# A change to a kernel

A Trainium2 kernel in raw Bass. Each change is traced through the code before it is run; then its result is given, and at the end why.

## The inputs

From the reference program:

~~~python
kernel_name = 'mk_seq_postln_d2_jaxref_r8_128fe3'
~~~

The reference program's inputs, by name, type and shape:

~~~text
L0_attn_x: float32 [16, 256, 128]
L0_attn_Wqkv: float32 [128, 384]
L0_attn_Wproj: float32 [128, 128]
L0_attn_bproj: float32 [128]
L0_attn_q_scale: float32 [8]
L0_attn_k_scale: float32 [8]
L0_ffn_gate_w: float32 [16, 128]
L0_ffn_w1: float32 [16, 128, 512]
L0_ffn_w2: float32 [16, 512, 128]
L1_attn_Wq: float32 [128, 128]
L1_attn_Wk: float32 [128, 128]
L1_attn_Wv: float32 [128, 1024]
L1_attn_Wo: float32 [1024, 128]
L1_ffn_cn_w1: float32 [128, 128]
L1_ffn_cn_b1: float32 [128]
L1_ffn_cn_w2: float32 [128, 64]
L1_ffn_cn_b2: float32 [64]
L1_ffn_cn_w3: float32 [64, 32]
L1_ffn_cn_b3: float32 [32]
L1_ffn_cn_w4: float32 [32, 1]
L1_ffn_cn_b4: float32 [1]
L1_ffn_gc_w1: float32 [128, 64]
L1_ffn_gc_b1: float32 [64]
L1_ffn_gc_w2: float32 [64, 32]
L1_ffn_gc_b2: float32 [32]
L1_ffn_gc_w3: float32 [32, 1]
L1_ffn_gc_b3: float32 [1]
L1_ffn_adaptive_range: float32 [1]
~~~

## The kernel

This version passes the check below. Parts that the changes do not touch are left out, as marked.

~~~python
from contextlib import ExitStack
import concourse.bass as bass
from concourse import mybir
FP32 = mybir.dt.float32
BF16 = mybir.dt.bfloat16
I32 = mybir.dt.int32
U32 = mybir.dt.uint32
ALU = mybir.AluOpType
ACT = mybir.ActivationFunctionType
AX = mybir.AxisListType
P = 128
B, N, C = 16, 256, 128
NB = N // P
T = B * N
H, HD = 16, 8
DV = 64
PAIRS = H // 2
QUADS = H // 4
EPS_LN = 1e-5
EPS_RMS = 1e-8
SCALE = HD ** -0.5
E, FF = 16, 512
CAP = int(1.25 * T / E)
CAP += CAP % 2
SLOTS = E * CAP
FC = FF // P
class Steps:
    def __init__(self, eng, sem, per_batch):
        self.eng, self.sem, self.per_batch = eng, sem, per_batch
# ... lines 30 to 32 left out
    def did(self, ins):
        ins.then_inc(self.sem, 1)
        self.n += 1
    def wait(self):
        self.eng.wait_ge(self.sem, self.base + self.n)
    def end(self):
        assert self.n == self.per_batch, (self.n, self.per_batch)
def at_least(eng, sem, value):
    if not isinstance(value, int) or value > 0:
        eng.wait_ge(sem, value)
# ... lines 43 to 57 left out
def real(b):
    return not isinstance(b, int) or 0 <= b < B
def unrolled(step, ahead, behind):
    for b in range(-ahead, B + behind):
        step(b, b // 2, b % 2)
Q_PARTS = (0, 1, 2, 0, 1, 0)
K_PARTS = (0, 0, 0, 1, 1, 2)
SLOT_LOADS = 2 * len(Q_PARTS)
RINGS = 3
P_RING = 4
# ... lines 68 to 74 left out
GUESS = float(0x5F3759DF)
def constants(nc, k, gate_w, q_scale, k_scale):
    with ExitStack() as ctx:
        sb = lambda name, shape, dt: ctx.enter_context(nc.sbuf_tensor(name, shape, dt))
        sem = lambda name: ctx.enter_context(nc.semaphore(name))
# ... lines 80 to 85 left out
        gps = ctx.enter_context(nc.psum_tensor("gate_ps", [P, E], FP32))
        filled, cut, loaded = sem("filled"), sem("cut"), sem("loaded")
# ... lines 88 to 143 left out
def l0_layer(nc, k, x, Wqkv, Wproj, bproj, w1, w2, x1_d, disp_d):
    SC = 4 * N
    CHUNKS = QUADS * NB
    RING = 4
    VW = 2 * HD
    VQ = 8 * VW + VW
    G2 = NB * H * 2
    def v_first(j):
        return VQ * j - VW * (j % 2)
    with ExitStack() as ctx:
        sb = lambda name, shape, dt: ctx.enter_context(nc.sbuf_tensor("l0_" + name, shape, dt))
        pb = lambda name, shape, dt: ctx.enter_context(nc.psum_tensor("l0_" + name, shape, dt))
        sem = lambda name: ctx.enter_context(nc.semaphore("l0_" + name))
        two = range(2)
# ... lines 158 to 176 left out
        o_sb = sb("o_sb", [P, 2 * N], FP32)
        rden = sb("rden", [P, NB * H], FP32)
        att = sb("att", [P, NB * C], FP32)
        attT = sb("attT", [P, N], FP32)
# ... lines 181 to 221 left out
        NORM, SPLIT, ATT, LN, POW, GATE, RANK = 17 + 2 * NB, 2, 2, 1 + 2 * NB + NB, 2, 6, 14
        CONTEXT_AT, GATES_AT = 1, 4
        STATS = 1 + 2 * NB
        V_OUT = NB
        W_IN = 16 * (1 + 2 * 4)
        ring_full = lambda b: (b // RINGS + 1) * 16 * SLOT_LOADS
        def rows(dram, b):
            return dram[b * N:(b + 1) * N, :].rearrange("(j p) c -> p j c", p=P)
# ... lines 230 to 241 left out
            def step(b, hb, p):
                o = 1 - p
                if real(b + 3):
                    at_least(sp, xT_ps, b + 2)
                    sp.dma_start(xin[o][:, :, :], rows(x, b + 3)).then_inc(x_in[o], 16)
                if real(b):
                    if real(b - 2):
                        sp.wait_ge(ln_step, (b - 2) * LN + 1)
                    sp.dma_start(xr[p][:, :, :], rows(x, b)).then_inc(xr_in[p], 16)
                early_loads(b)
                if real(b + 2):
                    i = (b + 2) % RINGS
                    if b + 2 < RINGS:
                        sp.wait_ge(cleared, 2 * RINGS)
                    else:
                        sp.wait_ge(scores_ps, (b + 3 - RINGS) * CHUNKS)
                    sp.wait_ge(hi_sb, b + 3)
                    load_slots(sp, 0, parts[p], q_ring[i], k_ring[i], stacks_in[i])
                    sp.wait_ge(split_step, (b + 3) * SPLIT)
                    load_slots(sp, 1, parts[p], q_ring[i], k_ring[i], stacks_in[i])
                    sp.wait_ge(lo_sb, b + 3)
                    load_slots(sp, 2, parts[p], q_ring[i], k_ring[i], stacks_in[i])
                if real(b - 1):
                    sp.wait_ge(ln_step, b * LN)
                    sp.dma_start(rows(x1_d, b - 1), x1[o][:, :, :]).then_inc(x1_out[o], 16)
# ... lines 267 to 285 left out
            def context(b, p, c):
                j, kb = divmod(c, NB)
                t, u = divmod(j, 2)
                if c == 0:
                    if b == 0:
                        pe.wait_ge(v_ones, 4)
                    at_least(pe, o_out, b)
                    pe.wait_ge(v_sb, (b + 1) * V_OUT)
                pe.wait_ge(probs_sb, b * CHUNKS + c + 1)
                for g in range(4):
                    f = v_first(j) + 32 * g
                    last = pe.matmul(ps_o[32 * g:32 * g + 32, t * N:(t + 1) * N], vpad[p][:, kb, f:f + 32],
                                     probs[c % RING][:, g * N:(g + 1) * N],
                                     start=u == 0 and kb == 0, stop=u == 1 and kb == NB - 1)
                last.then_inc(pv_done, 1)
# ... lines 301 to 395 left out
            def step(b, hb, p):
                o = 1 - p
                for c in range(CHUNKS):
                    if c == 0 and real(b + 2):
                        act.wait_ge(xT_ps, b + 3)
                        at_least(act, v_ps, b + 1)
                        act.activation(xT[p][:, :], ps_a[0][:, 0:N], ACT.Copy).then_inc(xT_sb, 1)
                    if c == 0 and real(b - 1):
                        act.wait_ge(pv_done, b * CHUNKS)
                        at_least(act, oT_ps, b - 1)
                        act.activation(o_sb[:, :], ps_o[:, :], ACT.Copy).then_inc(o_out, 1)
                    if c == 1 and real(b + 2):
                        act.wait_ge(qk_ps, b + 3)
                        if real(b + 1):
                            act.wait_ge(norm_step, (b + 1) * NORM + 1)
                        for j in range(NB):
                            act.activation(sq[:, j, :], ps_a[j][:, 0:2 * C], ACT.Square).then_inc(sq_sb, 1)
                    if c == CONTEXT_AT + 1 and real(b - 1):
                        act.wait_ge(attT_ps, b)
                        at_least(act, proj_ps, b - 1)
                        act.activation(attT[:, :], ps_b[:, 0:N], ACT.Copy).then_inc(attT_sb, 1)
                    if c == GATES_AT and real(b - 2):
                        act.wait_ge(x1T_ps, b - 1)
                        at_least(act, logit_ps, b - 2)
                        act.activation(x1T[:, :], ps_b[:, 0:N], ACT.Copy).then_inc(x1T_sb, 1)
                    if c == 6 and real(b + 2):
                        act.wait_ge(qkT_ps, b + 3)
                        if real(b):
                            act.wait_ge(stacks_in[b % RINGS], ring_full(b))
                        act.activation(parts[p][:, 0, :], ps_a[0][:, :], ACT.Copy).then_inc(hi_sb, 1)
                    if c < CHUNKS - 1 and real(b):
                        exponentials(b, c + 1)
                    if c == CHUNKS - 1 and real(b + 1):
                        exponentials(b + 1, 0)
                    if c == CHUNKS - 1 and real(b - 2):
                        act.wait_ge(gate_step, (b - 2) * GATE + 2)
                        if real(b - 3):
                            act.wait_ge(rank_step, (b - 2) * RANK)
                        act.activation(ex[:, :, :], below[:, :, :], ACT.Exp).then_inc(exp_sb, 1)
                    if c == CHUNKS - 1 and real(b + 1):
                        if b == -1:
                            act.wait_ge(v_ones, 4)
                        act.wait_ge(v_ps, b + 2)
                        at_least(act, pv_done, b * CHUNKS)
                        for j in range(NB):
                            dst = vpad[o][:, j, :].rearrange("p (q g w) -> p q g w", q=QUADS, w=VW)
                            act.activation(dst[:, :, 0:8:2, 0:HD],
                                           ps_a[1][:, j * C:(j + 1) * C].rearrange("p (q g w) -> p q g w", q=QUADS, w=HD),
                                           ACT.Copy).then_inc(v_sb, 1)
            unrolled(step, 2, 2)
        @block.vector
        def _(dve):
# ... lines 448 to 540 left out
            def step(b, hb, p):
                o = 1 - p
                if real(b - 1):
                    s = attn.batch(b - 1)
                    dve.wait_ge(oT_ps, b)
                    ctxs = ps_b[:, :].rearrange("p (n w) -> p n w", w=VW)
                    s.did(dve.reciprocal(rden[:, :], ctxs[:, :, HD]))
                    s.wait()
                    at_least(dve, attT_ps, b - 1)
                    s.did(dve.tensor_tensor(att[:, :].rearrange("p (n w) -> p n w", w=HD), ctxs[:, :, 0:HD],
                                            over(rden[:, :], HD), ALU.mult))
                    s.end()
                if real(b + 2):
# ... lines 554 to 624 left out
            def step(b, hb, p):
                o = 1 - p
                if real(b):
                    if b == 0:
                        pool.wait_ge(w_in, W_IN)
                    pool.wait_ge(xr_in[p], (hb + 1) * 16)
                    pool.tensor_tensor(xr[p][:, :, :], xr[p][:, :, :],
                                       b_proj[:, :].unsqueeze(1).broadcast_to([P, NB, C]), ALU.add).then_inc(xr_step, 1)
                if real(b - 1):
                    at_least(pool, ln_step, (b - 1) * LN + STATS)
                    pool.tensor_scalar(veps[:, :], mv[:, :, 1], EPS_LN, None, ALU.add).then_inc(pow_step, 1)
                    pool.wait_ge(pow_step, (b - 1) * POW + 1)
                    pool.tensor_tensor(rstd[:, :], veps[:, :], k["minus_half"][:, 0:NB], ALU.pow).then_inc(pow_step, 1)
                if real(b + 2):
                    pool.wait_ge(split_step, (b + 3) * SPLIT)
                    pool.tensor_tensor(parts[p][:, 2, :], rest[:, :], parts[p][:, 1, :], ALU.subtract).then_inc(lo_sb, 1)
                if real(b - 2):
                    if b == 2:
                        pool.wait_ge(disp_zero, 16 * (SLOTS // (5 * P)))
                    at_least(pool, rank_step, (b - 1) * RANK)
                    for j in range(NB):
                        pool.indirect_dma_start(out=disp_d, out_offset=bass.IndirectOffsetOnAxis(ap=sidx[p][:, j:j + 1], axis=0),
                                                in_=x1[p][:, j, :], in_offset=None).then_inc(sent[p], 16)
# ... lines 648 to 664 left out
def load_second_layer(pool, k, a, cleared, loaded):
    load = lambda dst, src: pool.dma_start(dst, src).then_inc(loaded, 16)
    column, repeated = (lambda v: v.unsqueeze(1)), (lambda v: v[None, :].broadcast_to([P, 1]))
    (w1, w2, w3, w4), (b1, b2, b3, b4) = k["cn_w"], k["cn_b"]
# ... lines 669 to 699 left out
def experts(nc, k, a, disp_d, eout_d):
    TILES = [(t, min(P, CAP - t)) for t in range(0, CAP, P)]
    FULL = CAP // P
    with ExitStack() as ctx:
        sb = lambda name, shape, dt: ctx.enter_context(nc.sbuf_tensor("ex_" + name, shape, dt))
        pb = lambda name, shape, dt: ctx.enter_context(nc.psum_tensor("ex_" + name, shape, dt))
        sem = lambda name: ctx.enter_context(nc.semaphore("ex_" + name))
        two = range(2)
# ... lines 708 to 719 left out
        W = len(w1_sb)
        w1, w2 = a["L0_ffn_w1"], a["L0_ffn_w2"]
        real = lambda e: not isinstance(e, int) or 0 <= e < E
        def expert(dram, e):
            return dram[e] if isinstance(e, int) else dram[bass.ds(e, 1)].rearrange("a b c -> (a b) c")
# ... lines 725 to 729 left out
        LOADS = 16 * len(list(tiles(disp_d, 0, xe[0])))
# ... lines 731 to 733 left out
            def step(e, he, q):
                p = q % 2
                if real(e + 3):
                    wait_apart(sp, k, (xeT_ps, e + 2))
                    for dram, sbuf in tiles(disp_d, e + 3, xe[1 - p]):
                        sp.dma_start(sbuf, dram).then_inc(xe_in[1 - p], 16)
                if real(e):
                    wait_apart(sp, k, (y_sb, (e + 1) * len(ye_parts)))
                    for dram, sbuf in tiles(eout_d, e, ye[p]):
                        sp.dma_start(dram, sbuf).then_inc(ye_out[p], 16)
                if real(e) and real(e + W):
                    wait_apart(sp, k, (y_ps, e + 1))
                    sp.dma_start(w1_sb[q][:, :], expert(w1, e + W)).then_inc(w_in[q], 16)
                    sp.dma_start(w2_sb[q][:, :, :], expert(w2, e + W).rearrange("(f p) c -> p f c", p=P)).then_inc(w_in[q], 16)
# ... lines 748 to 752 left out
            def step(e, he, q):
                p, o = q % 2, 1 - q % 2
                half = lambda d: (he * W + q + d) // 2 if isinstance(he, int) else he * (W // 2) + (q + d) // 2
                if real(e + 1):
                    qn = (q + 1) % W
                    pe.wait_ge(w_in[qn], ((he + (q + 1) // W) + 1) * 32)
                    pe.wait_ge(xeT_sb, e + 2)
                    for f in range(FC):
                        if f % 2 == 0:
                            at_least(pe, h_sb, (e + 1) * 2 - 1 + f // 2)
                        last = pe.matmul(ps_h[f // 2][:, f % 2, 0:CAP], w1_sb[qn][:, f * P:(f + 1) * P], xeT[o][:, :],
                                         start=True, stop=True)
                        if f % 2:
                            last.then_inc(h_ps, 1)
                if real(e + 2):
                    pe.wait_ge(xe_in[p], (half(2) + 1) * LOADS)
                    at_least(pe, xeT_sb, e + 2)
                    for t, n in TILES:
                        last = pe.transpose(ps_x[:, t:t + n], xe[p][0:n, t // P, :], k["ident"][0:n, 0:n])
                    last.then_inc(xeT_ps, 1)
                if real(e):
                    pe.wait_ge(h_sb, (e + 1) * 2)
                    at_least(pe, y_sb, (e - 1) * len(ye_parts))
                    for t, n in TILES:
                        for f in range(FC):
                            last = pe.matmul(ps_y[p][0:n, t // P * C:(t // P + 1) * C], hT[p][:, f, t:t + n],
                                             w2_sb[q][:, f, :], start=f == 0, stop=f == FC - 1)
                    last.then_inc(y_ps, 1)
            pipelined(pe, step, 2, 0, E, W, first=2)
        @block.scalar
        def _(act):
            def step(e, he, q):
                o = 1 - q % 2
                if real(e + 1):
                    for i in two:
                        act.wait_ge(h_ps, (e + 1) * 2 + i + 1)
                        at_least(act, y_ps, e)
                        act.activation(hT[o][:, 2 * i:2 * i + 2, :], ps_h[i][:, :, 0:CAP], ACT.Gelu_apprx_tanh).then_inc(h_sb, 1)
            pipelined(act, step, 2, 0, E, W, first=1)
# ... lines 792 to 800 left out
            def step(e, he, q):
                p = q % 2
                half = lambda d: (he * W + q + d) // 2 if isinstance(he, int) else he * (W // 2) + (q + d) // 2
                if real(e + 2):
                    dve.wait_ge(xeT_ps, e + 3)
                    at_least(dve, h_ps, (e + 1) * 2)
                    dve.tensor_copy(xeT[p][:, :], ps_x[:, 0:CAP]).then_inc(xeT_sb, 1)
                if real(e):
                    dve.wait_ge(y_ps, e + 1)
                    at_least(dve, ye_out[p], LOADS * half(0))
                    for r, c in ye_parts:
                        dve.tensor_copy(ye[p][r, c, :], ps_y[p][r, c.start * C:c.stop * C].rearrange("p (t c) -> p t c", c=C))\
                           .then_inc(y_sb, 1)
            pipelined(dve, step, 2, 0, E, W, first=2)
def l1_layer(nc, k, rden_d, x1_d, eout_d):
    PRE = 8
    with ExitStack() as ctx:
        sb = lambda name, shape, dt: ctx.enter_context(nc.sbuf_tensor("l1_" + name, shape, dt))
        pb = lambda name, shape, dt: ctx.enter_context(nc.psum_tensor("l1_" + name, shape, dt))
        sem = lambda name: ctx.enter_context(nc.semaphore("l1_" + name))
        two = range(2)
        w_qk_in, w_v, w_o, sums = k["w_qk_in"], k["w_v"], k["w_o"], k["sums"]
        w_qk = sb("w_qk", [P, 2 * C], FP32)
        index = sb("index", [P, NB], U32)
        eg = [sb(f"eg{i}", [P, NB, C], FP32) for i in two]
        xa = [sb(f"xa{i}", [P, NB, C], FP32) for i in two]
        y2 = sb("y2", [P, NB, C], FP32)
        x2 = [sb(f"x2_{i}", [P, NB, C], FP32) for i in range(X2_RING)]
        xT = [sb(f"xT{i}", [P, N], FP32) for i in two]
        stats2, stats3 = sb("stats2", [P, NB, 6], FP32), sb("stats3", [P, NB, 6], FP32)
        mv2, mv3 = sb("mv2", [P, NB, 2], FP32), sb("mv3", [P, NB, 2], FP32)
        veps2, veps3 = sb("veps2", [P, NB], FP32), sb("veps3", [P, NB], FP32)
        rstd2, rstd3 = sb("rstd2", [P, NB], FP32), sb("rstd3", [P, NB], FP32)
        parts = [sb(f"parts{i}", [P, 3, 2 * N], BF16) for i in two]
        rest = sb("rest", [P, 2 * N], FP32)
        q_ring, k_ring = k["q_ring"], k["k_ring"]
        values = [sb(f"values{i}", [P, NB, H * DV], FP32) for i in two]
        neg_max = sb("neg_max", [P, 3, 2, 2, 4], BF16)
        max_rows = [sb(f"max_rows{i}", [8, N], BF16) for i in two]
        probs = [sb(f"probs{i}", [P, 2, 2 * N], FP32) for i in range(P_RING)]
        ctxs = [sb(f"ctx{i}", [P, PAIRS, N], FP32) for i in two]
        rden = sb("rden", [P, N], FP32)
        rrep = sb("rrep", [P, 2, QUADS, N], FP32)
        y3 = sb("y3", [P, NB, C], FP32)
        by_key = pb("by_key", [P, 2, 512], FP32)
        by_query = pb("by_query", [P, 2, 512], FP32)
        ps_c = pb("ps_c", [P, 2, N], FP32)
        ps_v = pb("ps_v", [P, 512], FP32)
        ps_d = pb("ps_d", [P, 512], FP32)
        ps_m = pb("ps_m", [P, 512], FP32)
        w_turned = sem("w_turned")
        index_set, fetched, xa_in = sem("index_set"), [sem(f"fetched{i}") for i in two], [sem(f"xa_in{i}") for i in two]
        x2_step, pow2, pow3, x3_step = (sem(n) for n in ("x2_step", "pow2", "pow3", "x3_step"))
        xT_ps, xT_sb, qk_ps, hi_sb, split_step, lo_sb = (sem(n) for n in ("xT_ps", "xT_sb", "qk_ps", "hi_sb", "split_step", "lo_sb"))
        stacks_in = [sem(f"stacks_in{i}") for i in range(RINGS)]
        v_ps, v_sb = sem("v_ps"), sem("v_sb")
        query_ps, max_done, combined, rows_ps, rows_sb = (sem(n) for n in ("query_ps", "max_done", "combined", "rows_ps", "rows_sb"))
        rows_in = [sem(f"rows_in{i}") for i in two]
        key_ps, p_sb, masked, ctx_ps, ctx_sb, sum_ps = (sem(n) for n in ("key_ps", "p_sb", "masked", "ctx_ps", "ctx_sb", "sum_ps"))
        rden_sb, rden_out, rrep_in, divided, wo_ps = (sem(n) for n in ("rden_sb", "rden_out", "rrep_in", "divided", "wo_ps"))
        block = ctx.enter_context(nc.Block())
        turned = ps_m[0:8, :].bitcast(BF16)[:, 0:N]
        X2, X3, SPLIT, POW, V_OUT = 4 * NB, 1 + 3 * NB, 2, 2, 2 * NB
        ring_full = lambda b: (b // RINGS + 1) * 16 * SLOT_LOADS
        def rows(dram, b):
            return dram[b * N:(b + 1) * N, :].rearrange("(j p) c -> p j c", p=P)
        def steps(step):
            for b in range(-4, B + 2):
                step(b)
        @block.sync
        def _(sp):
            def rows_to_stack(b, half):
                sp.wait_ge(rows_sb, b * 2 + half + 1)
                for u in two:
                    row = 64 * u + 63
                    sp.dma_start(q_ring[b % RINGS][row:row + 1, 4 * half:4 * half + 4, :],
                                 max_rows[half][4 * u:4 * u + 4, :]).then_inc(rows_in[half], 16)
            def step(b):
                if real(b - 1):
                    sp.wait_ge(rden_sb, b)
                    sp.dma_start(rden_d, rden[:, :]).then_inc(rden_out, 16)
                    sp.wait_ge(rden_out, b * 16)
                    at_least(sp, divided, (b - 1) * QUADS)
                    src = rden_d.rearrange("(u e r) n -> u e r n", u=2, e=2)
                    for u in two:
                        sp.dma_start(rrep[u * DV:(u + 1) * DV, :, :, :],
                                     src[u, :, 0:QUADS, :].unsqueeze(0).broadcast_to([DV, 2, QUADS, N])).then_inc(rrep_in, 16)
                if real(b + 4):
                    at_least(sp, x2_step, (b + 2) * X2 + NB)
                    sp.dma_start(xa[b % 2][:, :, :], rows(x1_d, b + 4)).then_inc(xa_in[b % 2], 16)
                if real(b + 2):
                    i = (b + 2) % RINGS
                    at_least(sp, key_ps, (b + 3 - RINGS) * PRE)
                    sp.wait_ge(hi_sb, b + 3)
                    load_slots(sp, 0, parts[b % 2], q_ring[i], k_ring[i], stacks_in[i])
                    sp.wait_ge(split_step, (b + 3) * SPLIT)
                    load_slots(sp, 1, parts[b % 2], q_ring[i], k_ring[i], stacks_in[i])
                    sp.wait_ge(lo_sb, b + 3)
                    load_slots(sp, 2, parts[b % 2], q_ring[i], k_ring[i], stacks_in[i])
                if real(b + 1):
                    rows_to_stack(b + 1, 0)
                    rows_to_stack(b + 1, 1)
            steps(step)
        @block.tensor
        def _(pe):
            ident, ident_bf = k["ident"], k["ident_bf"]
            pe.wait_ge(w_turned, 1)
            def x_by_channel(b):
                if real(b):
                    pe.wait_ge(x2_step, (b + 1) * X2)
                    at_least(pe, rows_sb, b * 2 - 2)
                    for j in range(NB):
                        last = pe.transpose(ps_m[:, j * P:(j + 1) * P], x2[b % X2_RING][:, j, :], ident[:, :])
                    last.then_inc(xT_ps, 1)
            def queries_keys(b):
                if real(b):
                    pe.wait_ge(xT_sb, b + 1)
                    for s in two:
                        last = pe.matmul(ps_m[:, s * N:(s + 1) * N], w_qk[:, s * C:(s + 1) * C], xT[b % 2][:, :],
                                         start=True, stop=True)
                    last.then_inc(qk_ps, 1)
            def values_of(b, n):
                if real(b):
                    j, half = divmod(n, 2)
                    if n == 0:
                        at_least(pe, x3_step, (b - 3) * X3 + 1)
                    else:
                        pe.wait_ge(v_sb, b * V_OUT + n)
                    pe.matmul(ps_v[:, :], xT[b % 2][:, j * P:(j + 1) * P],
                              w_v[:, half * 512:(half + 1) * 512], start=True, stop=True).then_inc(v_ps, 1)
            def scores_by_query(b, c):
                if real(b):
                    i = b % RINGS
                    if c == 0:
                        pe.wait_ge(stacks_in[i], ring_full(b))
                    at_least(pe, max_done, b * PRE + c)
                    for u in two:
                        r = slice(64 * u, 64 * u + 64)
                        pe.matmul(by_query[0:64, u, P:3 * P], ident_bf[r, r], k["corner"][r, :],
                                  start=True, stop=False, skip_group_check=True)
                    for u in two:
                        r = slice(64 - 64 * u, 128 - 64 * u)
                        later = by_query[64:128, u, P:3 * P].rearrange("p (a k) -> p a k", k=P)[:, :, 64:P]
                        pe.matmul(later, ident_bf[r, r], k["corner"][r, :].rearrange("p (a k) -> p a k", k=P)[:, :, 0:64],
                                  start=True, stop=False, skip_group_check=True)
                    for u in two:
                        r = slice(64 * u, 64 * u + 63)
                        pe.matmul(by_query[:, u, 0:2 * P], q_ring[i][r, c, P:N], k_ring[i][r, c, :],
                                  start=False, stop=False, skip_group_check=True)
                    for u in two:
                        r = slice(64 * u, 64 * u + 63)
                        last = pe.matmul(by_query[:, u, 2 * P:3 * P], q_ring[i][r, c, 0:P], k_ring[i][r, c, 0:P],
                                         start=False, stop=True, skip_group_check=True)
                    last.then_inc(query_ps, 1)
            def maxima_by_head(b, half):
                if real(b):
                    pe.wait_ge(combined, b * 2 + half + 1)
                    if half == 0:
                        if real(b + 1):
                            pe.wait_ge(split_step, (b + 1) * SPLIT + 1)
                        else:
                            pe.wait_ge(split_step, b * SPLIT + 1)
                    else:
                        pe.wait_ge(rows_sb, b * 2 + 1)
                    for j, a in enumerate((2, 0)):
                        last = pe.transpose(turned[:, j * P:(j + 1) * P],
                                            neg_max[:, a, half, :, :].rearrange("p u h -> p (u h)"), ident_bf[:, :])
                    last.then_inc(rows_ps, 1)
            def scores_by_key(b, c):
                if real(b):
                    i = b % RINGS
                    if c % 4 == 0:
                        pe.wait_ge(rows_in[c // 4], (b + 1) * 32)
                    at_least(pe, p_sb, b * PRE + c)
                    for u in two:
                        r = slice(64 * u, 64 * u + 64)
                        pe.matmul(by_key[:, u, 0:N], k_ring[i][r, c, 0:P], q_ring[i][r, c, :], start=True, stop=True)
                    for u in two:
                        r = slice(64 * u, 64 * u + 64)
                        last = pe.matmul(by_key[:, u, N:N + P], k_ring[i][r, c, P:N], q_ring[i][r, c, P:N],
                                         start=True, stop=True)
                    last.then_inc(key_ps, 1)
            def context(b, c):
                if real(b):
                    if c == 0:
                        pe.wait_ge(v_sb, (b + 1) * V_OUT)
                    if c % 2 == 0:
                        at_least(pe, ctx_sb, b * QUADS + c // 2)
                    pe.wait_ge(masked, b * PRE + c + 1)
                    pr = probs[c % P_RING]
                    for kb, first, q0 in ((0, 0, 0), (1, N, P)):
                        for u in two:
                            h = PRE * u + c
                            last = pe.matmul(ps_c[u * DV:(u + 1) * DV, c % 2, q0:N],
                                             values[b % 2][:, kb, h * DV:(h + 1) * DV],
                                             pr[:, u, first:first + N - q0], start=kb == 0, stop=kb == 1)
                    if c % 2:
                        last.then_inc(ctx_ps, 1)
            def denominators(b, j):
                if real(b):
                    if j == 0:
                        at_least(pe, rden_sb, b)
                    for kb, first, q0 in ((0, 0, 0), (1, N, P)):
                        for g in range(4):
                            u, e = divmod(g, 2)
                            last = pe.matmul(ps_d[32 * g:32 * g + 32, q0:N], sums[:, j, :],
                                             probs[(2 * j + e) % P_RING][:, u, first:first + N - q0],
                                             start=j == 0 and kb == 0, stop=j == QUADS - 1 and kb == 1)
                    last.then_inc(sum_ps, 1)
            def project(b, j):
                if real(b):
                    if j == 0:
                        pe.wait_ge(divided, (b + 1) * QUADS)
                        pe.wait_ge(v_sb, min(b + 3, B) * V_OUT)
                    for i in range(PAIRS):
                        last = pe.matmul(ps_v[:, j * C:(j + 1) * C], ctxs[b % 2][:, i, j * P:(j + 1) * P], w_o[:, i, :],
                                         start=i == 0, stop=i == PAIRS - 1)
                    if j == NB - 1:
                        last.then_inc(wo_ps, 1)
            def step(b):
                x_by_channel(b + 2)
                scores_by_key(b, 2)
                context(b, 0)
                scores_by_query(b + 1, 1)
                scores_by_key(b, 3)
                context(b, 1)
                denominators(b, 0)
                queries_keys(b + 2)
                scores_by_query(b + 1, 2)
                scores_by_key(b, 4)
                context(b, 2)
                values_of(b + 1, 0)
                scores_by_query(b + 1, 3)
                scores_by_key(b, 5)
                context(b, 3)
                denominators(b, 1)
                values_of(b + 1, 1)
                scores_by_query(b + 1, 4)
                scores_by_key(b, 6)
                context(b, 4)
                maxima_by_head(b + 1, 0)
                values_of(b + 1, 2)
                scores_by_query(b + 1, 5)
                scores_by_key(b, 7)
                context(b, 5)
                denominators(b, 2)
                values_of(b + 1, 3)
                scores_by_query(b + 1, 6)
                scores_by_key(b + 1, 0)
                context(b, 6)
                project(b - 1, 0)
                scores_by_query(b + 1, 7)
                scores_by_key(b + 1, 1)
                context(b, 7)
                denominators(b, 3)
                project(b - 1, 1)
                maxima_by_head(b + 1, 1)
                scores_by_query(b + 2, 0)
            steps(step)
        @block.scalar
        def _(act):
            def exponential(b, c):
                if real(b):
                    act.wait_ge(key_ps, b * PRE + c + 1)
                    at_least(act, sum_ps, b * QUADS + c // 2 - P_RING // 2 + 1)
                    act.activation(probs[c % P_RING][:, :, 0:N + P], by_key[:, :, 0:N + P], ACT.Exp, scale=SCALE).then_inc(p_sb, 1)
            def x_out(b):
                if real(b):
                    act.wait_ge(xT_ps, b + 1)
                    at_least(act, v_ps, (b - 1) * V_OUT)
                    act.activation(xT[b % 2][:, :], ps_m[:, 0:N], ACT.Copy).then_inc(xT_sb, 1)
            def high_part(b):
                if real(b):
                    act.wait_ge(qk_ps, b + 1)
                    if real(b - 2):
                        act.wait_ge(stacks_in[(b - 2) % RINGS], ring_full(b - 2))
                    act.activation(parts[b % 2][:, 0, :], ps_m[:, :], ACT.Copy).then_inc(hi_sb, 1)
            def values_out(b, n):
                if real(b):
                    j, half = divmod(n, 2)
                    act.wait_ge(v_ps, b * V_OUT + n + 1)
                    if n == 0:
                        at_least(act, ctx_ps, (b - 1) * QUADS)
                    act.activation(values[b % 2][:, j, half * 512:(half + 1) * 512], ps_v[:, :], ACT.Copy).then_inc(v_sb, 1)
            def context_out(b, j):
                if real(b):
                    act.wait_ge(ctx_ps, b * QUADS + j + 1)
                    at_least(act, wo_ps, b - 1)
                    act.activation(ctxs[b % 2][:, 2 * j:2 * j + 2, :], ps_c[:, :, :], ACT.Copy).then_inc(ctx_sb, 1)
            def maxima_out(b, half):
                if real(b):
                    act.wait_ge(rows_ps, b * 2 + half + 1)
                    at_least(act, rows_in[half], b * 32)
                    act.activation(max_rows[half][:, :], turned, ACT.Copy).then_inc(rows_sb, 1)
            def step(b):
                x_out(b + 2)
                exponential(b, 2)
                exponential(b, 3)
                context_out(b, 0)
                high_part(b + 2)
                exponential(b, 4)
                values_out(b + 1, 0)
                exponential(b, 5)
                context_out(b, 1)
                values_out(b + 1, 1)
                exponential(b, 6)
                maxima_out(b + 1, 0)
                values_out(b + 1, 2)
                exponential(b, 7)
                context_out(b, 2)
                values_out(b + 1, 3)
                exponential(b + 1, 0)
                exponential(b + 1, 1)
                context_out(b, 3)
                maxima_out(b + 1, 1)
            steps(step)
        @block.vector
        def _(dve):
            dve.tensor_copy(w_qk[:, :].rearrange("p (s r c h) -> p (s r) c h", s=2, r=2, h=8),
                            w_qk_in[:, :].rearrange("p (s r h c) -> p (s r) c h", s=2, r=2, c=HD)).then_inc(w_turned, 1)
            added, layer3, split = Steps(dve, x2_step, X2), Steps(dve, x3_step, X3), Steps(dve, split_step, SPLIT)
            def statistics(s, y, stats, mv, pow_sem, b):
                s.wait()
                for j in range(NB):
                    s.did(dve.bn_stats(stats[:, j, :], y[:, j, :]))
                s.wait()
                at_least(dve, pow_sem, b * POW)
                for j in range(NB):
                    s.did(dve.bn_aggr(mv[:, j, :], stats[:, j, :]))
            def normalise(s, y, mv, rstd, pow_sem, b, out):
                dve.wait_ge(pow_sem, (b + 1) * POW)
                for j in range(NB):
                    s.did(dve.tensor_scalar(out[:, j, :], y[:, j, :], mv[:, j, 0:1], rstd[:, j:j + 1], ALU.subtract, ALU.mult))
                s.end()
            def add_expert(b):
                if real(b):
                    s = added.batch(b)
                    at_least(dve, x2_step, b * X2)
                    dve.wait_ge(xa_in[b % 2], (b // 2 + 1) * 16)
                    dve.wait_ge(fetched[b % 2], (b // 2 + 1) * 16 * NB)
                    for j in range(NB):
                        col = b * NB + j
                        s.did(dve.scalar_tensor_tensor(y2[:, j, :], eg[b % 2][:, j, :], k["weight"][:, col:col + 1],
                                                       xa[b % 2][:, j, :], ALU.mult, ALU.add))
                    statistics(s, y2, stats2, mv2, pow2, b)
            def second_input(b):
                if real(b):
                    at_least(dve, xT_ps, b - X2_RING + 1)
                    normalise(added, y2, mv2, rstd2, pow2, b, x2[b % X2_RING])
            def add_attention(b):
                if real(b):
                    s = layer3.batch(b)
                    at_least(dve, x3_step, b * X3)
                    dve.wait_ge(wo_ps, b + 1)
                    s.did(dve.tensor_tensor(y3[:, :, :], ps_v[:, 0:N].rearrange("p (j c) -> p j c", j=NB),
                                            x2[b % X2_RING][:, :, :], ALU.add))
                    statistics(s, y3, stats3, mv3, pow3, b)
            def third_input(b):
                if real(b):
                    normalise(layer3, y3, mv3, rstd3, pow3, b, k["x3"][:, b * NB:(b + 1) * NB, :])
            def maxima(b, c):
                if real(b):
                    half, h = divmod(c, 4)
                    dve.wait_ge(query_ps, b * PRE + c + 1)
                    if h == 0:
                        at_least(dve, rows_ps, (b - 1) * 2 + half + 1)
                    dve.tensor_reduce(neg_max[:, :, half, :, h].rearrange("p a u -> p u a"),
                                      by_query[:, :, 0:3 * P].rearrange("p u (a q) -> p u a q", a=3),
                                      AX.X, ALU.max, negate=True).then_inc(max_done, 1)
                    if h == 3:
                        dve.wait_ge(max_done, b * PRE + c + 1)
                        dve.tensor_tensor(neg_max[:, 0, half, :, :], neg_max[:, 0, half, :, :], neg_max[:, 1, half, :, :],
                                          ALU.min).then_inc(combined, 1)
            def reciprocals(b):
                if real(b):
                    dve.wait_ge(sum_ps, (b + 1) * QUADS)
                    at_least(dve, rden_out, b * 16)
                    dve.reciprocal(rden[:, :], ps_d[:, 0:N]).then_inc(rden_sb, 1)
            def divide(b, j):
                if real(b):
                    dve.wait_ge(ctx_sb, b * QUADS + j + 1)
                    dve.wait_ge(rrep_in, (b + 1) * 32)
                    dve.tensor_tensor(ctxs[b % 2][:, 2 * j:2 * j + 2, :], ctxs[b % 2][:, 2 * j:2 * j + 2, :],
                                      rrep[:, :, j, :], ALU.mult).then_inc(divided, 1)
            def lower_parts(b):
                if real(b):
                    s = split.batch(b)
                    dve.wait_ge(hi_sb, b + 1)
                    at_least(dve, lo_sb, b)
                    s.did(dve.tensor_tensor(rest[:, :], ps_m[:, :], parts[b % 2][:, 0, :], ALU.subtract))
                    s.wait()
                    s.did(dve.tensor_copy(parts[b % 2][:, 1, :], rest[:, :]))
                    s.end()
            def step(b):
                reciprocals(b - 1)
                add_attention(b - 2)
                maxima(b + 1, 1)
                add_expert(b + 3)
                maxima(b + 1, 2)
                third_input(b - 2)
                lower_parts(b + 2)
                maxima(b + 1, 3)
                second_input(b + 3)
                maxima(b + 1, 4)
                divide(b - 1, 0)
                divide(b - 1, 1)
                maxima(b + 1, 5)
                divide(b - 1, 2)
                divide(b - 1, 3)
                maxima(b + 1, 6)
                maxima(b + 1, 7)
                maxima(b + 2, 0)
            steps(step)
        @block.gpsimd
        def _(pool):
            def root(pow_sem, step_sem, done, mv, veps, rstd, b):
                if real(b):
                    pool.wait_ge(step_sem, done)
                    pool.tensor_scalar(veps[:, :], mv[:, :, 1], EPS_LN, None, ALU.add).then_inc(pow_sem, 1)
                    pool.wait_ge(pow_sem, b * POW + 1)
                    pool.tensor_tensor(rstd[:, :], veps[:, :], k["minus_half"][:, 0:NB], ALU.pow).then_inc(pow_sem, 1)
            def mask(b, c):
                if real(b):
                    pool.wait_ge(p_sb, b * PRE + c + 1)
                    corners = probs[c % P_RING][:, :, :].rearrange("p u (a q) -> p (u a) q", q=N)[:, :, 0:P]
                    pool.affine_select(out=corners, in_=corners, compare_op=ALU.is_ge, fill=0.0, base=0,
                                       pattern=[[0, 4], [1, P]], channel_multiplier=-1).then_inc(masked, 1)
            def gather(b):
                if real(b):
                    at_least(pool, x2_step, (b - 2) * X2 + NB)
                    at_least(pool, fetched[1 - b % 2], 16 * NB * ((b + 1) // 2))
                    pool.tensor_copy(index[:, :], k["fetch"][:, b * NB:(b + 1) * NB]).then_inc(index_set, 1)
                    pool.wait_ge(index_set, b + 1)
                    for j in range(NB):
                        pool.indirect_dma_start(out=eg[b % 2][:, j, :], out_offset=None, in_=eout_d,
                                                in_offset=bass.IndirectOffsetOnAxis(ap=index[:, j:j + 1], axis=0))\
                            .then_inc(fetched[b % 2], 16)
            def low_part(b):
                if real(b):
                    pool.wait_ge(split_step, (b + 1) * SPLIT)
                    pool.tensor_tensor(parts[b % 2][:, 2, :], rest[:, :], parts[b % 2][:, 1, :], ALU.subtract).then_inc(lo_sb, 1)
            def step(b):
                mask(b, 2)
                root(pow3, x3_step, (b - 2) * X3 + 1 + 2 * NB, mv3, veps3, rstd3, b - 2)
                mask(b, 3)
                root(pow2, x2_step, (b + 3) * X2 + 3 * NB, mv2, veps2, rstd2, b + 3)
                mask(b, 4)
                low_part(b + 2)
                mask(b, 5)
                gather(b + 4)
                mask(b, 6)
                mask(b, 7)
                mask(b + 1, 0)
                mask(b + 1, 1)
            steps(step)
def coupling_layer(nc, k, out, debug=None):
    CYCLES, HALVES, GROUPS, GB = 3, 2, 4, 4
    W = GB * P
    HB = GROUPS * GB
    BATCHES = HB // NB
    F2, F3 = C // 2, C // 4
    Q = C // 4
    with ExitStack() as ctx:
        sb = lambda name, shape, dt: ctx.enter_context(nc.sbuf_tensor("cn_" + name, shape, dt))
        pb = lambda name, shape, dt: ctx.enter_context(nc.psum_tensor("cn_" + name, shape, dt))
        sem = lambda name: ctx.enter_context(nc.semaphore("cn_" + name))
        two = range(2)
        x3 = k["x3"]
        cur = sb("cur", [P, HALVES * HB, C], FP32)
        (w1, w2, w3, w4), (b1, b2, b3, b4) = k["cn_w"], k["cn_b"]
        (g1, g2, g3), (gb1, gb2, gb3), spread = k["gc_w"], k["gc_b"], k["spread"]
        g3_rep = sb("g3_rep", [F3, P], FP32)
        spread_g, spread_t = sb("spread_g", [P, 1], FP32), sb("spread_t", [P, 1], FP32)
        xT = [sb(f"xT{i}", [P, W], FP32) for i in two]
        h1 = [sb(f"h1_{i}", [P, W], FP32) for i in range(GROUPS)]
        h2 = [sb(f"h2_{i}", [P, W], FP32) for i in two]
# ... lines 1277 to 1300 left out
        STAT = 3
        BY_ACT = 7
        SETUP = 5
        G = 3
# ... lines 1305 to 1315 left out
        def _(pe):
            def turn(n, s, src, g):
                at_least(pe, moved, (n - 2) * GROUPS + g + 1)
                at_least(pe, xT_sb, n * GROUPS + g - 1)
                for j in range(GB):
                    last = pe.transpose(ps_t[g % 2][:, j * P:(j + 1) * P], src[:, s * HB + g * GB + j, :], k["ident"][:, :])
                last.then_inc(t_ps, 1)
            def layer1(n, g):
# ... lines 1324 to 1348 left out
            def global_net(s):
# ... lines 1350 to 1356 left out
                pe.matmul(ps_z[:, 0:BATCHES], g3_rep[:, :], gh2[:, :], start=True, stop=True).then_inc(g_ps, 1)
            def run(n, s, src, before=True):
                if before:
                    layer2(n - 1, 1)
                turn(n, s, src, 0)
                turn(n, s, src, 1)
                if before:
                    layer3(n - 1)
                layer1(n, 0)
                turn(n, s, src, 2)
                if before:
                    layer4(n - 1)
                layer1(n, 1)
                turn(n, s, src, 3)
                layer1(n, 2)
                layer2(n, 0)
# ... lines 1373 to 1451 left out
        def _(dve):
# ... lines 1453 to 1480 left out
            def quarters(t, b):
                return t[:, b, :].rearrange("p (q w) -> p q w", w=Q)
            def move(n, s, src, g):
                in_place = src is cur
                aside_step = (n - 2) * GROUPS + g
                if in_place:
                    at_least(dve, moved, n * GROUPS + g - 1)
                for j in range(GB):
                    t = s * HB + g * GB + j
                    b = g * GB + j
                    x = quarters(src, t)
                    to = aside[g % 2][:, j, :, :] if in_place else quarters(cur, t)[:, 0:4:3, :]
                    last = dve.scalar_tensor_tensor(to, x[:, 2:0:-1, :], coupling[:, b:b + 1], x[:, 0:4:3, :], ALU.mult, ALU.add)
# ... lines 1494 to 1496 left out
                for j in range(GB):
                    t = s * HB + g * GB + j
                    b = g * GB + j
                    x = quarters(src, t)
                    last = dve.scalar_tensor_tensor(quarters(cur, t)[:, 1:3, :], x[:, 3::-3, :], minus_coupling[:, b:b + 1],
                                                    x[:, 1:3, :], ALU.mult, ALU.add)
# ... lines 1503 to 1517 left out
                dve.wait_ge(moved_last, group + 1)
                for j in range(group * GB, (group + 1) * GB):
                    last = dve.bn_stats(stats[:, j, :], y[:, j, :])
                s.did(last)
                s.wait()
                for j in range(group * GB, (group + 1) * GB):
                    last = dve.bn_aggr(mv[:, j, :], stats[:, j, :])
                s.did(last)
                s.wait()
                s.did(dve.tensor_scalar(veps[:, blocks], mv[:, blocks, 1], EPS_LN, None, ALU.add))
                s.end()
            def shifts(group):
                blocks = slice(group * GB, (group + 1) * GB)
                dve.wait_ge(root_set, group + 1)
                dve.scalar_tensor_tensor(shift[:, blocks], mv[:, blocks, 0], -1.0, rstd[:, blocks], ALU.mult, ALU.mult)\
                   .then_inc(shift_set, 1)
            def norm(group):
                dve.wait_ge(root_set, group + 1)
                for j in range(group * GB, (group + 1) * GB):
                    last = dve.tensor_scalar(result[:, j, :], y[:, j, :], mv[:, j, 0:1], rstd[:, j:j + 1],
                                             ALU.subtract, ALU.mult)
                last.then_inc(normed[group], 1)
            for s in two:
                for g in range(GROUPS):
                    sums(s, g)
                if s == 1:
                    couple(0, 0)
                    for g in range(GROUPS):
                        move(0, 0, x3, g)
                global_part(s)
            for n in range(1, HALVES * (CYCLES - 1)):
                couple(n, n % 2)
                for g in range(GROUPS):
                    move(n, n % 2, x3 if n < HALVES else cur, g)
            for s in two:
                n = HALVES * (CYCLES - 1) + s
                couple(n, s)
                for g in range(GROUPS):
                    move_last(n, s, g)
                    statistics(s * GROUPS + g)
                    if s * GROUPS + g > 0:
                        shifts(s * GROUPS + g - 1)
            for group in range(BY_ACT, HALVES * GROUPS):
                norm(group)
        @block.gpsimd
        def _(pool):
            def put_back(n, s, g):
                pool.wait_ge(middle_moved, (n - 2) * GROUPS + g + 1)
                blocks = slice(s * HB + g * GB, s * HB + (g + 1) * GB)
                pool.tensor_copy(cur[:, blocks, :].rearrange("p b (q w) -> p b q w", w=Q)[:, :, 0:4:3, :],
                                 aside[g % 2][:, :, :, :]).then_inc(moved, 1)
            def add(s, g):
                blocks = slice(s * HB + g * GB, s * HB + (g + 1) * GB)
                pool.wait_ge(moved, (HALVES * (CYCLES - 2) + s) * GROUPS + g + 1)
                pool.tensor_tensor(y[:, blocks, :], x3[:, blocks, :], cur[:, blocks, :], ALU.add).then_inc(added, 1)
            for n in range(HALVES, HALVES * (CYCLES - 1)):
                for g in range(GROUPS):
                    put_back(n, n % 2, g)
                if n >= HALVES * (CYCLES - 2):
                    for g in range(GROUPS):
                        add(n % 2, g)
            for group in range(HALVES * GROUPS):
                blocks = slice(group * GB, (group + 1) * GB)
                pool.wait_ge(stat_step, (group + 1) * STAT)
                pool.tensor_tensor(rstd[:, blocks], veps[:, blocks], k["minus_half"][:, 0:GB], ALU.pow).then_inc(root_set, 1)
def program(nc, a, out, debug=None):
    x = a["L0_attn_x"].rearrange("b n c -> (b n) c")
    scratch = lambda name, shape, dt: nc.dram_tensor(name, shape, dt, kind="Internal").ap()
    x1_d = scratch("x1_d", [T, C], FP32) if not debug else debug["x1"]
    disp_d = scratch("disp_d", [SLOTS + T, C], FP32)
    eout_d = scratch("eout_d", [SLOTS, C], FP32) if not debug else debug["eout"]
    rden_d = scratch("rden_d", [P, N], FP32)
    with ExitStack() as ctx:
        sb = lambda name, shape, dt: ctx.enter_context(nc.sbuf_tensor(name, shape, dt))
        k = {
            "ident": sb("ident", [P, P], FP32), "ident_bf": sb("ident_bf", [P, P], BF16),
            "tri_bf": sb("tri_bf", [P, P], BF16), "ones_bf": sb("ones_bf", [P, P], BF16),
            "ones": sb("ones", [P, P], FP32), "corner": sb("corner", [P, 2 * P], BF16),
            "zeros": sb("zeros", [P, 5 * C], FP32), "minus_half": sb("minus_half", [P, 4], FP32),
            "backwards": sb("backwards", [P, E], FP32), "gate_T": sb("gate_T", [P, E], FP32),
            "slots_before": sb("slots_before", [P, E], FP32), "slots_end": sb("slots_end", [P, E], FP32),
            "dump": sb("dump", [P, NB], FP32), "qks": sb("qks", [P, HD], FP32),
            "minus_bound": sb("minus_bound", [P, 1], FP32),
            "w1": [sb(f"w1_{i}", [P, FF], FP32) for i in range(4)],
            "w2": [sb(f"w2_{i}", [P, FC, C], FP32) for i in range(4)],
            "w_in": [ctx.enter_context(nc.semaphore(f"expert_in{i}")) for i in range(4)],
            "constants_set": ctx.enter_context(nc.semaphore("constants_set")),
            "fetch": sb("fetch", [P, T // P], U32), "weight": sb("weight", [P, T // P], FP32),
            "q_ring": [sb(f"q_ring{i}", [P, H // 2, N], BF16) for i in range(RINGS)],
            "k_ring": [sb(f"k_ring{i}", [P, H // 2, N], BF16) for i in range(RINGS)],
            **second_layer_weights(sb),
            "x3": sb("x3", [P, T // P, C], FP32),
        }
        constants(nc, k, a["L0_ffn_gate_w"], a["L0_attn_q_scale"], a["L0_attn_k_scale"])
        l0_layer(nc, k, x, a["L0_attn_Wqkv"], a["L0_attn_Wproj"], a["L0_attn_bproj"],
                 a["L0_ffn_w1"], a["L0_ffn_w2"], x1_d, disp_d)
        experts(nc, k, a, disp_d, eout_d)
        l1_layer(nc, k, rden_d, x1_d, eout_d)
        coupling_layer(nc, k, out, debug)
_INS = ['L0_attn_x', 'L0_attn_Wqkv', 'L0_attn_Wproj', 'L0_attn_bproj',
        'L0_attn_q_scale', 'L0_attn_k_scale', 'L0_ffn_gate_w', 'L0_ffn_w1',
        'L0_ffn_w2', 'L1_attn_Wq', 'L1_attn_Wk', 'L1_attn_Wv',
        'L1_attn_Wo', 'L1_ffn_cn_w1', 'L1_ffn_cn_b1', 'L1_ffn_cn_w2',
        'L1_ffn_cn_b2', 'L1_ffn_cn_w3', 'L1_ffn_cn_b3', 'L1_ffn_cn_w4',
        'L1_ffn_cn_b4', 'L1_ffn_gc_w1', 'L1_ffn_gc_b1', 'L1_ffn_gc_w2',
        'L1_ffn_gc_b2', 'L1_ffn_gc_w3', 'L1_ffn_gc_b3', 'L1_ffn_adaptive_range']
def kernel(**inputs):
    import numpy as np
    import concourse.bacc as bacc
    from concourse.bass_utils import run_bass_kernel_spmd
    nc = bacc.Bacc("TRN2", target_bir_lowering=False, num_devices=1)
    arrays, tensors = {}, {}
    for name in _INS:
        array = np.ascontiguousarray(inputs[name])
        arrays[f"in_{name}_dram"] = array
        tensors[name] = nc.dram_tensor(f"in_{name}_dram", array.shape, mybir.dt.from_np(array.dtype), kind="ExternalInput").ap()
    out = nc.dram_tensor("out_0_dram", (B, N, C), FP32, kind="ExternalOutput").ap()
    program(nc, tensors, out.rearrange("b n c -> (b n) c"))
    result = run_bass_kernel_spmd(nc, [arrays], core_ids=[0])
    return result.results[0]["out_0_dram"]
~~~

## The check

Each version is built for the chip and then run in the instruction-level simulator with its race detector on. The run must end, and the outputs must be finite and agree with the reference within bounds. A version can fail by a data race, a semaphore race, a deadlock, NaN or inf, wrong values, a read of memory that it has not written, or a refusal by the build. The simulator fills memory that was never written with NaN and refuses most reads of bytes that still belong to an earlier tile. The race detector takes semaphore waits and drains, with what follows from them, as order. Queue order serves between TensorE's matmuls and transposes, except in the row-tile case below; on another engine it does not order a compute instruction's write after an earlier compute instruction's read, whatever the distance. It also counts as data races, when nothing orders them, two engines on one PSUM bank and 32-partition quadrant, reads included; two matmuls from different row tiles of one tiling mode into one bank and quadrant; and two Pool instructions in which different Q7 cores both read or both write the same 16 partitions, the cores being counted from each operand's start partition. A wait on an engine's compute instruction covers its earlier compute instructions. Most reads of SBUF or PSUM bytes last written under another tensor's name are refused, padding included.

## Change 1, to the kernel above

~~~diff
--- before.py
+++ after.py
@@ -1048,11 +1048,14 @@
                 scores_by_query(b + 1, 6)
                 scores_by_key(b + 1, 0)
                 context(b, 6)
-                project(b - 1, 0)
+                if b != B - 1:
+                    project(b - 1, 0)
                 scores_by_query(b + 1, 7)
                 scores_by_key(b + 1, 1)
                 context(b, 7)
                 denominators(b, 3)
+                if b == B - 1:
+                    project(b - 1, 0)
                 project(b - 1, 1)
                 maxima_by_head(b + 1, 1)
                 scores_by_query(b + 2, 0)
@@ -1192,7 +1195,8 @@
                     s.did(dve.tensor_copy(parts[b % 2][:, 1, :], rest[:, :]))
                     s.end()
             def step(b):
-                reciprocals(b - 1)
+                if b != B:
+                    reciprocals(b - 1)
                 add_attention(b - 2)
                 maxima(b + 1, 1)
                 add_expert(b + 3)
@@ -1202,6 +1206,8 @@
                 maxima(b + 1, 3)
                 second_input(b + 3)
                 maxima(b + 1, 4)
+                if b == B - 1:
+                    reciprocals(b)
                 divide(b - 1, 0)
                 divide(b - 1, 1)
                 maxima(b + 1, 5)
~~~

### Trace

1. The hunks in order:
- Tensor `step`: for `b != B - 1`, `project(b - 1, 0)` stays put. At b=15 it moves behind `context(15, 7)` and `denominators(15, 3)`. It touches `ps_v`, `ctxs[0]`, and waits on `divided` and `v_sb`.
- Vector `step`, top: `reciprocals(b - 1)` is skipped at b=16. It touches `ps_d`, `rden`, `sum_ps`, `rden_out`, `rden_sb`.
- Vector `step`, middle: at b=15, `reciprocals(15)` runs before `divide(14, 0)`.

2. Counts. At b=15, `project(14, 0)` runs once, only later. At b=16, `b != 15` holds, so `project(15, 0)` runs in its old place. `reciprocals(0)` to `reciprocals(14)` run at b=1 to 15, and `reciprocals(15)` runs in the middle of b=15; at b=16 it is skipped. `rden_sb` still ends at 16. Earlier trips, such as b=7, are unchanged.

3. Does the new order close a cycle? `reciprocals(15)` waits `sum_ps` 64, the increment of `denominators(15, 3)`, while `divide(14, *)` stands behind it. In its old place `project(14, 0)`, waiting `divided` 60, would have blocked the tensor queue before that denominator. The move puts it after. In tensor step 15, `denominators(15, 0)` waits `rden_sb` 15, met by `reciprocals(14)` at the top of vector step 15. `context(15, 6)` waits `ctx_sb` 63. `context_out(15, 2)` waits `wo_ps` 14, posted by `project(13, 1)` in tensor step 14. `exponential(15, 7)` waits `sum_ps` 62, from `denominators(15, 1)`. `third_input(13)` needs the Pool root of 13, between masks whose `p_sb` waits are met. Batch-16 maxima are not real. None needs `divide(14, *)`, so no cycle.

4. Is `rden` overwritten while its DMA still reads it? `at_least(dve, rden_out, b * 16)` at b=15 demands 240, the full count of fifteen stores. The sync engine's step 15 issues the fifteenth after `rden_sb` 15. That closes it for SBUF, and `sum_ps` 64 covers the read of `ps_d`.

5. Does late projection disturb `ps_v`? `project(14, 0)` waits `divided` 60 and `v_sb` min(17, 16)*4 = 64. `add_attention(13)`, the previous reader, precedes `divide(14, *)` on Vector, so the `divided` wait covers it. `project(15, 0)` waits `divided` 64, whose divides follow `add_attention(14)`. `ctxs[0]` has no batch-16 writer. Closed.

6. What about the DRAM scratch `rden_d`? In sync step 15 the lines are `sp.wait_ge(rden_sb, 15)`, the store `sp.dma_start(rden_d, rden[:, :])`, the wait for `rden_out` 240, the wait for `divided` 56, then two loads `sp.dma_start(rrep[...], src[...])` with `rrep_in` rising to 480. Those loads read rows of `rden_d`. The other branches test batches 19, 17 and 16, all false. Step 16 then opens with `sp.wait_ge(rden_sb, 16)` and stores batch 15 over all of `rden_d`. What orders this write after the two reads?

7. Before the change, `reciprocals(15)` stood behind `divide(14, 0)`, which does `dve.wait_ge(rrep_in, (b + 1) * 32)` = 480. The `rden_sb` 16 increment therefore carried completion of both loads. After the change, `reciprocals(15)` precedes that wait. The latest `rrep_in` wait before it is 14*32 = 448, from `divide(13, 3)` in vector step 14. Its own waits are `rden_out` 240, which the store posts before the loads begin, and `sum_ps` 64.

8. Could `sum_ps` 64 carry it indirectly? The tensor path to `denominators(15, 3)` was listed in step 3; its only waiter on `divided` 60 now comes later. Scalar and Pool waits on that path are on keys, sums, contexts and `wo_ps` 14, on `p_sb` for the masks, and on `x3_step` 96 and `pow3` 27 in the Pool root of 13. None descends from `rrep_in` 480. Nor does the sync engine wait on `rrep_in`; the `divided` 60 wait in step 16 comes after the store. Both DMAs sit on one queue, but the Trainium skill's DMA page states that DMAs through the same engine are not ordered and that the completion semaphore is the ordering available. The write of batch 15 and the reads of batch 14 overlap in `rden_d` with no order.

9. Other places: `rrep` itself stays guarded by `divided` 60 before batch 15's loads, so `rrep_in` 480 cannot be met by later increments. Shapes, operands and space are unchanged, so no refusal or unwritten read appears.

10. Weighing: deadlock is excluded by step 3, and the semaphore counts hold. The missing order on `rden_d` is structural on every schedule, even if the loads usually finish early and the values come out right. The forecast is a data race in DRAM between the last `rden_d` store and the preceding broadcast loads.

Verdict before the run: it fails with a data race (chance of passing: 10 in 100).

### Result

The version failed with a data race.

~~~text
RaceCondition: Single-core race (core 0)
WRITE(rden_d) without proper synchronization with prior op READ(rden_d) that updates l1_rrep_in to 464, but this WRITE only waited on l1_rrep_in >= 448. Both are SDMA packets (numbered per (queue, engine) ring, over the whole run, in the order their producers registered them): prior is packets on HWDGE queue of SP (qSPDynamicHW) engines 0,1,2,3,4,5,6,7,8,9,10,11,12,13,14,15 (#663 on engine 0); current is packets on HWDGE queue of SP (qSPDynamicHW) engines 0,1,2,3,4,5,6,7,8,9,10,11,12,13,14,15 (#665 on engine 0): the two DMAs spray these bytes over their engines differently (or the simulator do [cut]
Prior Instruction I-6375 :  SP DMACopy wait:S[l1_divided]>=56 out=[dt.float32@l1_rrep_set:[[2048, 64], [1024, 2], [1, 1024]]] in=[dt.float32@rden_d_set:[[0, 64], [8192, 2], [1, 1024]]] queue=qSPDynamicHW mode=Copy oob_is_err=True cce_op=AluOpType.bypass single_packet=False ant_dge_precooked=False  update:S[l1_rrep_in]+=16
Current Instruction I-6378 :  SP DMACopy wait:S[l1_rden_sb]>=16 out=[dt.float32@rden_d_set:[[256, 128], [1, 256]]] in=[dt.float32@l1_rden_set:[[256, 128], [1, 256]]] queue=qSPDynamicHW mode=Copy oob_is_err=True cce_op=AluOpType.bypass single_packet=False ant_dge_precooked=True  update:S[l1_rden_out]+=16
~~~

## Trying a fix

Steps 6 to 8 found this fault: I-6378, the batch 15 store, inherits `rrep_in` 448; I-6375 raises it to 464 and its sibling to 480. `sp` issues both sides, so its wait before the store also guards every earlier trip. The message's spray explanation is cut.

~~~diff
--- before.py
+++ after.py
@@ -879,4 +879,5 @@
                 if real(b - 1):
                     sp.wait_ge(rden_sb, b)
+                    at_least(sp, rrep_in, (b - 1) * 32)
                     sp.dma_start(rden_d, rden[:, :]).then_inc(rden_out, 16)
                     sp.wait_ge(rden_out, b * 16)
~~~

At b=16 the store waits for `rrep_in` 480, so both batch 14 loads have finished reading `rden_d`. Those loads are issued in step 15 after `divided` 56 and need nothing later, so the wait cannot close a cycle. At b=1 the count is 0 and no wait is emitted. No count or space changes. The remaining risk is a second fault hidden in the moved projection or reciprocal; their waits on `divided` 60 and `sum_ps` 64 appear to cover them. Chance of passing: 93 in 100.

The patched version passed the check.

The pass shows that ordering the `rden_d` store after the preceding loads is enough for the check, which finds no second fault behind it; the patched version was not run on a chip. The patch cures the fault and keeps all moved calls. It gives up the overlap of the last store with those loads. On the trips whose reciprocals still follow the divides, the wait repeats order that Vector already supplied.

## Why change 1 failed

Within one ring a later packet's write follows an earlier packet's read, but nothing orders packets across engines. The Trainium skill's DMA page names the completion semaphore as the ordering available. Before the change, Vector's own wait in `divide(14, 0)` stood ahead of `reciprocals(15)` and passed that order to the store. With that wait now behind `reciprocals(15)`, a chip could load batch 15's reciprocals for batch 14; how often was not measured.

The trace in hindsight. The forecast was right. Steps 6 to 8 decided it: the shared scratch, the lost wait and the lower count that remained. Step 8's remark on one queue is wider than the rule, since a write after a read in one ring is ordered; the spread over engines leaves the race. The pass of the patched version, which keeps the moved calls, bears out in the simulator what step 3 says of deadlock and step 5 of `ps_v`. The decision rested on no left-out lines.

To carry over. When an instruction that posts a semaphore is moved ahead of another instruction's wait on the same queue, recount which completions that semaphore still carries. Check above all a DRAM scratch whose next store relies on it to follow earlier DMA loads.
